# A change to a kernel

A Trainium2 kernel in Tile for eight cores. Each change is traced through the code before it is run; then its result is given, and at the end why.

## The inputs

From the reference program:

~~~python
kernel_name = 'mk_sandwich_d1_jaxref_r8_28b76e'
_drawn_inputs = setup_float32
def setup_float32(seed: int=0):
    np.random.seed(seed)
    _w = jnp.asarray
    def _L0_attn_setup():
        import jax, jax.numpy as jnp
        import numpy as np
        N_HEAD = 32
        ROPE_BASE = 10000.0
        def _rope_cos_sin(T, n_elem, dtype):
            theta = 1.0 / ROPE_BASE ** (jnp.arange(0, n_elem, 2, dtype=dtype) / n_elem)
            seq_idx = jnp.arange(T, dtype=dtype)
            idx_theta = jnp.outer(seq_idx, theta)
            idx_theta2 = jnp.concatenate([idx_theta, idx_theta], axis=-1)
            return (jnp.cos(idx_theta2), jnp.sin(idx_theta2))
        def _apply_rope(x, cos, sin):
            d2 = x.shape[-1] // 2
            rot = jnp.concatenate([-x[..., d2:], x[..., :d2]], axis=-1)
            return x * cos + rot * sin
        key = jax.random.key(0)
        k1, k2, k3, k4 = jax.random.split(key, 4)
        B, T, C = (1, 256, 512)
        s_in = 1.0 / np.sqrt(C)
        return {'x': jax.random.normal(k1, (B, T, C), jnp.float32), 'w_attn': jax.random.normal(k2, (3 * C, C), jnp.float32) * s_in, 'w_proj': jax.random.normal(k3, (C, C), jnp.float32) * s_in, 'adapter_wte': jax.random.normal(k4, (10, C), jnp.float32), 'gating': jnp.ones((1,), jnp.float32)}
    _L0_attn_in = _L0_attn_setup()
    def _L0_ffn_setup():
        import jax, jax.numpy as jnp
        import numpy as np
        D = 512
        F = 1376
        B, S = (4, 256)
        key = jax.random.key(0)
        k_x, k_g, k_u, k_d = jax.random.split(key, 4)
        scale = 0.02
        return {'x': jax.random.normal(k_x, (B, S, D), dtype=jnp.float32), 'W_gate': jax.random.normal(k_g, (F, D), dtype=jnp.float32) * scale, 'W_up': jax.random.normal(k_u, (F, D), dtype=jnp.float32) * scale, 'W_down': jax.random.normal(k_d, (D, F), dtype=jnp.float32) * scale}
    _L0_ffn_in = _L0_ffn_setup()
    _d = {'L0_attn_x': _L0_attn_in['x'], 'L0_attn_w_attn': _L0_attn_in['w_attn'], 'L0_attn_w_proj': _L0_attn_in['w_proj'], 'L0_attn_adapter_wte': _L0_attn_in['adapter_wte'], 'L0_attn_gating': _L0_attn_in['gating'], 'L0_ffn_W_gate': _L0_ffn_in['W_gate'], 'L0_ffn_W_up': _L0_ffn_in['W_up'], 'L0_ffn_W_down': _L0_ffn_in['W_down']}
    _x0 = _d['L0_attn_x']
    _d['L0_attn_x'] = jax.random.normal(jax.random.fold_in(jax.random.key(0), 1), (2, 1024, 512), dtype=_x0.dtype)
    del _x0
    return _d
def setup_float32(seed=0):
    import zlib
    import numpy as np
    out = dict(_drawn_inputs(seed))
    spreads = {}
    factors = {}
    for name, (base, spread) in spreads.items():
        noise = np.random.default_rng([zlib.crc32(name.encode()), seed]).standard_normal(out[name].shape)
        drawn = base * np.exp(spread * noise) if base else spread * noise
        out[name] = jnp.asarray(drawn.astype(out[name].dtype))
    for name, factor in factors.items():
        out[name] = (out[name] * factor).astype(out[name].dtype)
    return out
def setup_inputs():
    return {k: jnp.asarray(v).astype(jnp.bfloat16) for k, v in setup_float32(0).items()}
~~~

## The kernel

This version passes the check below.

~~~python
from contextlib import ExitStack
import numpy as np
import ml_dtypes
import concourse.bass as bass
from concourse import mybir
BF = mybir.dt.bfloat16
F32 = mybir.dt.float32
ACTF = mybir.ActivationFunctionType
ALU = mybir.AluOpType
AX = mybir.AxisListType
T = 1024
C = 512
HD = 16
NH = 8
AT = 10
FH = 688
EXCH = [(0, 512), (512, 512)]
GQ = 256
def input_shard_spec():
    return {
        "L0_attn_w_proj": (("core_a", "core_b", "hbm"), None),
        "L0_ffn_W_gate": ("core_a", ("core_b", "hbm")),
        "L0_ffn_W_up": ("core_a", ("core_b", "hbm")),
        "L0_ffn_W_down": (("core_a", "core_b", "hbm"), None),
    }
def _constants():
    bf = ml_dtypes.bfloat16
    theta = 1.0 / 10000.0 ** (np.arange(0, HD, 2, dtype=np.float32) / HD)
    ang = np.outer(np.arange(T, dtype=np.float32), theta)
    ang = np.concatenate([ang, ang], axis=1).T
    cos = np.tile(np.cos(ang), (NH, 1)).astype(bf)
    sin = np.tile(np.sin(ang), (NH, 1)).astype(bf)
    rot = np.zeros((128, 128), np.float32)
    for h in range(NH):
        for d in range(8):
            rot[h * HD + d + 8, h * HD + d] = -1.0
            rot[h * HD + d, h * HD + d + 8] = 1.0
    p = np.arange(128)
    pos = p // HD
    head = 4 * (pos // 2 % 2) + 2 * (pos // 4) + pos % 2
    small = np.zeros((128, 32), np.float32)
    for m in range(4):
        small[:, 24 + m] = pos % 4 == m
    for h in range(NH):
        small[:, 8 + h] = head == h
        small[:80, 16 + h] = p[:80] // AT == h
    small[:, 2] = 1e-5
    small[:, 3] = -0.5
    sq = np.concatenate([np.eye(128), rot], axis=1).astype(bf)
    return np.concatenate([cos, sin], axis=1), sq, small
def kernel(tc, ins, outs):
    nc = tc.nc
    pid = nc.partition_id()
    batch = pid // 4
    hg = pid % 4
    trig_np, sq_np, small_np = _constants()
    trig_d = nc.inline_tensor(trig_np, name="trig")
    sq_d = nc.inline_tensor(sq_np, name="sqc")
    small_d = nc.inline_tensor(small_np, name="smallc")
    x = ins["L0_attn_x"]
    w_attn = ins["L0_attn_w_attn"]
    w_proj = ins["L0_attn_w_proj"]
    wte = ins["L0_attn_adapter_wte"]
    gating = ins["L0_attn_gating"]
    Wg = ins["L0_ffn_W_gate"]
    Wu = ins["L0_ffn_W_up"]
    Wd = ins["L0_ffn_W_down"]
    out = outs[0]
    groups = [list(range(8))]
    V, G, A, PE = nc.vector, nc.gpsimd, nc.scalar, nc.tensor
    ET = mybir.EngineType
    st = ExitStack()
    with st:
        cst = st.enter_context(tc.sbuf_pool(name="cst", bufs=1))
        wk = st.enter_context(tc.sbuf_pool(name="wk", bufs=2))
        pS = st.enter_context(tc.psum_pool(name="pS", bufs=2))
        pY = st.enter_context(tc.psum_pool(name="pY", bufs=1))
        pM = st.enter_context(tc.psum_pool(name="pM", bufs=3))
        st.enter_context(tc.manual_schedule(engines={ET.PE, ET.Activation, ET.DVE, ET.SP, ET.Pool}))
        def ctile(shape, dt, name):
            return cst.tile(shape, dt, name=name)
        xres = [ctile([128, C], BF, f"xres{e}") for e in range(2)]
        def load_x(e, eng):
            eng.dma_start(out=xres[e][:], in_=x[:, bass.ds(pid * 64 + 512 * e, 64), :])
        def load_w(i, eng):
            rows = w_attn[bass.ds(hg * 128 + i * C, 128), :]
            eng.dma_start(out=wat[:, i, :], in_=rows)
        sq = ctile([128, 256], BF, "sq")
        small = ctile([128, 32], F32, "small")
        wat = ctile([128, 3, C], BF, "wat")
        trig = ctile([128, 2, T], BF, "trig")
        trig_src = trig_d[:, :].rearrange("p (a t) -> p a t", a=2)
        wte8 = ctile([80, C], BF, "wte8")
        gt = ctile([80, 1], BF, "gt")
        wpn = ctile([64, C], BF, "wpn")
        wdn = ctile([64, 2 * FH], BF, "wdn")
        wdl = ctile([64, 96], BF, "wdl")
        wgu = ctile([128, 2, 6, 128], BF, "wgu")
        load_x(0, nc.sync)
        nc.scalar.dma_start(out=sq[:], in_=sq_d[:, :])
        load_w(0, nc.scalar)
        load_x(1, nc.sync)
        load_w(1, nc.scalar)
        load_w(2, nc.sync)
        nc.gpsimd.dma_start(out=small[:], in_=small_d[:, :])
        nc.scalar.dma_start(out=trig[:, :, 0:512], in_=trig_src[:, :, 0:512])
        nc.sync.dma_start(out=wpn[:], in_=w_proj[:, :])
        nc.sync.dma_start(out=wdn[:], in_=Wd[:, :])
        nc.sync.dma_start(out=wdl[:].rearrange("p (a f) -> p a f", a=2),
                          in_=Wd[:, :].rearrange("p (a f) -> p a f", a=2)[:, :, 640:688])
        for i, w in enumerate((Wg, Wu)):
            nc.sync.dma_start(out=wgu[:, i, 0:5, :], in_=w[0:640, :].rearrange("(t p) c -> p t c", p=128))
            nc.sync.dma_start(out=wgu[0:48, i, 5, :], in_=w[640:688, :])
        nc.sync.dma_start(out=trig[:, :, 512:T], in_=trig_src[:, :, 512:T])
        nc.gpsimd.dma_start(out=wte8[:], in_=wte[None, :, :].broadcast_to([NH, AT, C]))
        nc.gpsimd.dma_start(out=gt[:], in_=gating[None, :].broadcast_to([80, 1]))
        xTr = [ctile([128, 8, 4, 64], BF, f"xTr{e}") for e in range(2)]
        wpdall = ctile([128, 8, 15, 64], BF, "wpdall")
        wgall = ctile([128, 8, 2, FH], BF, "wgall")
        rcs = [ctile([128, 8, nq // 8], BF, f"rc{e}") for e, (q0, nq) in enumerate(EXCH)]
        oalls = [[ctile([128, 8, C], BF, "oall0")], [ctile([128, 8, 256], BF, f"oall1{k}") for k in range(2)]]
        shared = [t[:] for t in xTr + [wpdall, wgall] + rcs + oalls[0] + oalls[1]]
        cx = st.enter_context(tc.collective(replica_groups=groups, shared_outs=shared, sems=len(shared)))
        sems = dict(zip([ap.tensor.name for ap in shared], cx.sems))
        incs = {}
        def send(dst, dst_ap, src, **pattern):
            k = dst[:].tensor.name
            incs[k] = cx.remote_dma_broadcast_einops(dst_ap, src, remote_sem=sems[k], **pattern)
        def arrive(dst):
            k = dst[:].tensor.name
            cx.wait_inc(sems[k], incs[k], acquire=[dst[:]])
        A2A = dict(rearrange="R p (S t) -> S p R t")
        AG = dict(repeat="R p f -> S p R f")
        ident = sq[:, 0:128]
        rotT = sq[:, 128:256]
        mhalf = small[:, 3:4]
        wm = ctile([128, 256], BF, "wm")
        V.memset(wm[:], 0.0)
        avb = ctile([80, NH, HD + 1], BF, "avb")
        G.memset(avb[:], 0.0)
        zero = wm[:, 0:128]
        va = ctile([128, 8, NH, 32], BF, "va")
        G.memset(va[:], 1.0)
        wpd = ctile([128, 15, 64], BF, "wpd")
        V.memset(wpd[96:128, 14, :], 0.0)
        junk = ctile([128, 8], BF, "junk")
        A.activation(junk[:], wm[:, 0:8], ACTF.Exp)
        ps = pM.tile([128, 256], F32, name="ps_warm", tag="m")
        for i in range(20):
            PE.matmul(ps[:], wm[:, 0:128], wm[:], start=True, stop=True)
        ycur = {0: pY.tile([128, 2, 256], F32, name="y")}
        started = set()
        def warm(k):
            if ycur:
                ((g, y),) = ycur.items()
            else:
                g, y = None, pY.tile([128, 2, 256], F32, name="y")
            for i in range(k):
                PE.matmul(y[:, 0, :], zero, wm[:], start=g not in started, stop=True, skip_group_check=True)
        def rstd_of(rs, var, n, p=128):
            V.tensor_scalar(rs, var, 1e-5, None, ALU.add)
            G.tensor_tensor(rs, rs, mhalf[0:p, :].broadcast_to([p, n]), ALU.pow)
        waT = ctile([128, 3, 4, 128], BF, "waT")
        def attn_weight(i):
            ps = pM.tile([128, 4, 128], BF, name="ps_wa", tag="m")
            for cc in range(4):
                o = ps[:, cc, :]
                if i < 2:
                    o = o.rearrange("p (r h e) -> p h r e", r=2, h=2)
                PE.transpose(o, wat[:, i, cc * 128:(cc + 1) * 128], ident)
            A.copy(waT[:, i, :, :], ps[:])
        xTs = [ctile([128, 2, 4, 4, 64], BF, f"xTs{e}") for e in range(2)]
        qk = ctile([128, 2, T], BF, "qk")
        kT = ctile([128, 4, T], BF, "kT")
        def stat_rows(src, n):
            s6 = wk.tile([128, 6], F32, name="s6", bufs=4)
            mv = wk.tile([128, 2], F32, name="mvt", bufs=4)
            rs = wk.tile([128, 1], F32, name="rst", bufs=4)
            V.bn_stats(s6[0:n, :], src)
            V.bn_aggr(mv[0:n, :], s6[0:n, :])
            rstd_of(rs[0:n, :], mv[0:n, 1:2], 1, n)
            return mv, rs
        def tokens(e, mv, rs):
            xn = wk.tile([128, C], BF, name="xn")
            V.tensor_scalar(xn[:], xres[e][:], mv[:, 0:1], rs[:], ALU.subtract, ALU.mult)
            for b in range(2):
                ps = pM.tile([128, 4, 64], BF, name="ps_xt", tag="m")
                for cc in range(4):
                    PE.transpose(ps[:, cc, :], xn[64 * b:64 * b + 64, cc * 128:(cc + 1) * 128],
                                 ident[64 * b:64 * b + 64, 64 * b:64 * b + 64])
                (A.copy if b else V.tensor_copy)(
                    xTs[e][:, b, :, :, :], ps[:, None, :, :].broadcast_to([128, 4, 4, 64]))
            send(xTr[e], xTr[e][:].rearrange("p r a t -> p r (a t)"), xTs[e][:].rearrange("p b s a t -> p (b s a t)"),
                 **A2A)
        def quarter(qt, act=False):
            copy = A.copy if act else V.tensor_copy
            xr, r0 = xTr[qt // 2], 4 * (qt % 2)
            sl = slice(qt * 256, qt * 256 + 256)
            ps = pM.tile([128, 2, 256], F32, name="ps_qk", tag="m")
            for i in range(2):
                for cc in range(4):
                    PE.matmul(ps[:, i, :], waT[:, i, cc, :], xr[:, r0:r0 + 4, cc, :], start=cc == 0, stop=cc == 3)
                if i == 0 and not act:
                    yield
            yield
            raw = wk.tile([128, 2, 256], BF, name="raw")
            copy(raw[:], ps[:])
            t1 = wk.tile([128, 2, 256], BF, name="t1")
            t2 = wk.tile([128, 2, 256], BF, name="t2")
            V.tensor_tensor(t1[:], raw[:], trig[:, 0:1, sl].broadcast_to([128, 2, 256]), ALU.mult)
            yield
            ps = pM.tile([128, 2, 256], F32, name="ps_rot", tag="m")
            PE.matmul(ps[:].rearrange("p i t -> p (i t)"), rotT, raw[:].rearrange("p i t -> p (i t)"), start=True,
                      stop=True)
            yield
            V.tensor_tensor(t2[:], ps[:], trig[:, 1:2, sl].broadcast_to([128, 2, 256]), ALU.mult)
            V.tensor_tensor(qk[:, :, sl], t1[:], t2[:], ALU.add)
            for m in range(4):
                V.tensor_scalar(kT[:, m, sl], qk[:, 1, sl], small[:, 24 + m:25 + m], None, ALU.mult)
            yield
            ps = pM.tile([128, 2, NH, HD], F32, name="ps_v", tag="m")
            for t in range(2):
                for cc in range(4):
                    for b in range(2):
                        PE.matmul(ps[64 * b:64 * b + 64, t, :, :], xr[:, r0 + 2 * t + b, cc, :], waT[:, 2, cc, :],
                                  start=cc == 0, stop=cc == 3)
            yield
            copy(va[:, qt * 2:qt * 2 + 2, :, 0:HD], ps[:])
            yield
        akb = ctile([128, NH, AT], BF, "akb")
        def adapter():
            wteT = ctile([128, 4, 80], BF, "wteT")
            ps = pM.tile([128, 4, 80], BF, name="ps_wte", tag="m")
            for cc in range(4):
                PE.transpose(ps[:, cc, :], wte8[:, cc * 128:(cc + 1) * 128], ident[0:80, 0:80])
            A.copy(wteT[:], ps[:])
            yield
            hmg = ctile([80, NH], F32, "hmg")
            V.tensor_scalar(hmg[:], small[0:80, 16:24], gt[:], None, ALU.mult)
            V.tensor_copy(avb[:, :, HD], small[0:80, 16:24])
            ps = pM.tile([128, 512], F32, name="ps_ak", tag="m")
            for cc in range(4):
                PE.matmul(ps[:, 0:AT], waT[:, 1, cc, :], wteT[:, cc, 0:AT], start=cc == 0, stop=cc == 3)
            V.tensor_tensor(akb[:], ps[:, None, 0:AT].broadcast_to([128, NH, AT]),
                            small[:, 8:16].unsqueeze(2).broadcast_to([128, NH, AT]), ALU.mult)
            ps = pM.tile([128, 512], F32, name="ps_av", tag="m")
            for cc in range(4):
                PE.matmul(ps[0:80, 0:128], wteT[:, cc, :], waT[:, 2, cc, :], start=cc == 0, stop=cc == 3)
            V.tensor_tensor(avb[:, :, 0:HD], ps[0:80, 0:128].rearrange("p (h d) -> p h d", h=NH),
                            hmg[:].unsqueeze(2).broadcast_to([80, NH, HD]), ALU.mult)
            yield
        wgT = ctile([128, 2, FH], BF, "wgT")
        wgl = ctile([128, 4, 2, 2, 48], BF, "wgl")
        def chunk_in(c):
            if c < 10:
                f0 = (c // 5) * FH + (c % 5) * 128
                return wdn[:, f0:f0 + 128]
            return wdl[:]
        def wpd_part():
            ps = pM.tile([128, 16, 64], BF, name="ps_wpd", tag="m")
            for cc in range(4):
                PE.transpose(ps[:, cc, :], wpn[:, cc * 128:(cc + 1) * 128], ident[0:64, 0:64])
            for c in range(11):
                np_ = 128 if c < 10 else 96
                PE.transpose(ps[0:np_, 4 + c, :], chunk_in(c), ident[0:64, 0:64])
            V.tensor_copy(wpd[:, 0:14, :], ps[:, 0:14, :])
            V.tensor_copy(wpd[0:96, 14, :], ps[0:96, 14, :])
            send(wpdall, wpdall[:].rearrange("p r a b -> p r (a b)"), wpd[:].rearrange("p a b -> p (a b)"), **AG)
        def wgu_part():
            for i in range(2):
                ps = pM.tile([128, FH], BF, name="ps_wg", tag="m")
                for c in range(6):
                    k = 128 if c < 5 else 48
                    PE.transpose(ps[:, c * 128:c * 128 + k], wgu[0:k, i, c, :], ident[0:k, 0:k])
                yield
                V.tensor_copy(wgT[:, i, :], ps[:])
            send(wgall, wgall[:].rearrange("p r a b -> p r (a b)"), wgT[:].rearrange("p a b -> p (a b)"), **AG)
            yield
        def ffn_arrive():
            arrive(wpdall)
            arrive(wgall)
            G.tensor_copy(wgl[:].rearrange("p g u b f -> p (g u) b f"),
                          wgall[:, :, :, 640:688].rearrange("p (b g) u f -> p (g u) b f", b=2))
        yTs = [ctile([128, nq], BF, f"yT{e}") for e, (q0, nq) in enumerate(EXCH)]
        def width(g, j):
            return GQ if j <= 2 * g else 128
        def scores(g, j, hf):
            n = width(g, j)
            qs = g * GQ + GQ - n
            s = pS.tile([128, 2, 2, 256], F32, name="s")
            for eo in range(2):
                for r in range(2):
                    rr = 64 * r
                    PE.matmul(s[:, r, eo, 0:n], kT[rr:rr + 64, 2 * hf + eo, j * 128:(j + 1) * 128],
                              qk[rr:rr + 64, 0, qs:qs + n], start=eo == 0, stop=True, skip_group_check=True)
            return s
        def expo(g, j, hf, s):
            n = width(g, j)
            pt = wk.tile([128, 4, 256], BF, name="pt", bufs=6)
            A.activation(pt[:, :, 0:n], s[:, :, :, 0:n].rearrange("p a b n -> p (a b) n"), ACTF.Exp, scale=0.25)
            if j >= 2 * g:
                d = pt[:, :, 0:128]
                G.affine_select(d, d, pattern=[[0, 4], [1, 128]], compare_op=ALU.is_ge, fill=0.0, base=0,
                                channel_multiplier=-1)
            return pt
        def adapter_part(g):
            sa = pM.tile([128, 512], F32, name="sa", tag="m")
            PE.matmul(sa[0:80, 0:GQ], akb[:], qk[:, 0, g * GQ:g * GQ + GQ], start=True, stop=True)
            pa = wk.tile([80, GQ], BF, name="pa")
            A.activation(pa[:], sa[0:80, 0:GQ], ACTF.Exp, scale=float(1.0 / np.sqrt(C)))
            yield
            ya = pM.tile([128, 2, NH, HD + 1], F32, name="ya", tag="m")
            for u in range(2):
                PE.matmul(ya[:, u, :, :].rearrange("p h d -> p (h d)"), pa[:, u * 128:u * 128 + 128],
                          avb[:].rearrange("p h d -> p (h d)"), start=u == 0, stop=True, skip_group_check=True)
            yield
            rda = wk.tile([128, 2, NH], F32, name="rda")
            V.reciprocal(rda[:], ya[:, :, :, HD])
            V.tensor_tensor(yad[g][:].rearrange("p u h d -> p (u h) d"),
                            ya[:, :, :, 0:HD].rearrange("p u h d -> p (u h) d"),
                            rda[:].rearrange("p u h -> p (u h)").unsqueeze(2).broadcast_to([128, 2 * NH, HD]),
                            ALU.mult)
            yield
        def av(g, j, hf, pt):
            n = width(g, j)
            if g not in ycur:
                ycur[g] = pY.tile([128, 2, GQ], F32, name="y")
            y = ycur[g]
            started.add(g)
            for r in range(4):
                PE.matmul(y[32 * r:32 * r + 32, hf, GQ - n:GQ], va[:, j, 4 * hf + r, :], pt[:, r, 0:n],
                          start=j == 0 and hf == 0, stop=True, skip_group_check=True)
        yraw, yad = {}, {}
        def finish_y(g):
            q0 = g * GQ
            if g < 3:
                yield 1
            raw = yraw.pop(g)
            yp = pM.tile([128, 2, NH, 32], BF, name="yp", tag="m")
            for u in range(2):
                for hf in range(2):
                    PE.transpose(yp[:, u, 4 * hf:4 * hf + 4, :].rearrange("p r d -> p (r d)"),
                                 raw[:, hf, u * 128:u * 128 + 128], ident)
            rd = wk.tile([128, 2, NH], F32, name="rd")
            yy = wk.tile([128, 2, NH, HD], BF, name="yy")
            V.reciprocal(rd[:], yp[:, :, :, HD])
            V.tensor_tensor(yy[:].rearrange("p u h d -> p (u h) d"),
                            yp[:, :, :, 0:HD].rearrange("p u h d -> p (u h) d"),
                            rd[:].rearrange("p u h -> p (u h)").unsqueeze(2).broadcast_to([128, 2 * NH, HD]),
                            ALU.mult)
            V.tensor_tensor(yy[:], yy[:], yad.pop(g)[:], ALU.add)
            if g == 3:
                warm(10)
            yield 1
            ps = pM.tile([128, 2, 128], BF, name="ps_yt", tag="m")
            for u in range(2):
                PE.transpose(ps[:, u, :], yy[:, u, :, :].rearrange("p h d -> p (h d)"), ident)
            for e, (e0, nq) in enumerate(EXCH):
                if e0 <= q0 < e0 + nq:
                    V.tensor_copy(yTs[e][:, q0 - e0:q0 - e0 + GQ], ps[:].rearrange("p u n -> p (u n)"))
                    if q0 + GQ == e0 + nq:
                        send(rcs[e], rcs[e][:], yTs[e][:], **A2A)
                        if g == 3:
                            warm(8)
                        tails.append(layer_tail(e))
            yield
        prog = {}
        def layer_tail(e):
            q0, nq = EXCH[e]
            t = nq // 8
            n = 2 * t
            fin = e == 1
            if not fin:
                yield 2
                ffn_arrive()
            arrive(rcs[e])
            rc = rcs[e]
            ps = pM.tile([128, 512], F32, name="ps_pr", tag="m")
            for cc in range(4):
                for b in range(2):
                    PE.matmul(ps[b * t:(b + 1) * t, :], rc[:, 4 * b + cc, :], wpdall[:, :, cc, :],
                              start=cc == 0, stop=cc == 3)
            mv, rs = stat_rows(ps[0:n, :], n)
            yield 1
            x1 = wk.tile([128, C], F32, name="x1")
            V.scalar_tensor_tensor(x1[:], ps[:], rs[:], xres[e][:], ALU.mult, ALU.add)
            shift = wk.tile([128, 1], F32, name="shift")
            V.tensor_tensor(shift[:], mv[:, 0:1], rs[:], ALU.mult)
            mv, rs = stat_rows(x1[0:n, :], n)
            yield 1
            if fin:
                warm(20)
            x1s = wk.tile([128, C], F32, name="x1s")
            G.tensor_tensor(x1s[:], x1[:], shift[:].broadcast_to([128, C]), ALU.subtract)
            xm = wk.tile([128, C], BF, name="xm")
            V.tensor_scalar(xm[0:n, :], x1[0:n, :], mv[0:n, 0:1], rs[0:n, :], ALU.subtract, ALU.mult)
            yield 1
            if not fin:
                yield 1
            ps = pM.tile([128, 4, 128], BF, name="ps_xt2", tag="m")
            for cc in range(4):
                PE.transpose(ps[:, cc, 0:n], xm[0:n, cc * 128:(cc + 1) * 128], ident[0:n, 0:n])
            x2T = wk.tile([128, 4, 128], BF, name="x2T")
            V.tensor_copy(x2T[:, :, 0:n], ps[:, :, 0:n])
            if fin:
                warm(5)
            yield 1
            hT = wk.tile([128, 11, 128], BF, name="hT")
            def gate_up(c0, ps, gus=(0, 1)):
                ncn = min(2, 11 - c0)
                np_ = 128 if c0 < 10 else 96
                for gu in gus:
                    for ci in range(ncn):
                        c = c0 + ci
                        for cc in range(4):
                            if c < 10:
                                f0 = (c % 5) * 128
                                lhs = wgall[:, cc + 4 * (c // 5), gu, f0:f0 + 128]
                            else:
                                lhs = wgl[:, cc, gu, :, :].rearrange("p b f -> p (b f)")
                            PE.matmul(ps[0:np_, gu, ci, 0:n], lhs, x2T[:, cc, 0:n], start=cc == 0, stop=cc == 3)
            def silu(c0, ps):
                ncn = min(2, 11 - c0)
                np_ = 128 if c0 < 10 else 96
                sg = wk.tile([128, 2, 128], F32, name="sg")
                A.activation(sg[0:np_, 0:ncn, 0:n], ps[0:np_, 0, 0:ncn, 0:n], ACTF.Silu)
                V.tensor_tensor(hT[0:np_, c0:c0 + ncn, 0:n], sg[0:np_, 0:ncn, 0:n], ps[0:np_, 1, 0:ncn, 0:n], ALU.mult)
            def silu_act(c0, ps):
                ncn = min(2, 11 - c0)
                np_ = 128 if c0 < 10 else 96
                th = wk.tile([128, 2, 128], BF, name="th")
                A.activation(th[0:np_, 0:ncn, 0:n], ps[0:np_, 0, 0:ncn, 0:n], ACTF.Tanh, scale=0.5)
                return th
            def silu_dve(c0, ps, th):
                ncn = min(2, 11 - c0)
                np_ = 128 if c0 < 10 else 96
                sg = wk.tile([128, 2, 128], F32, name="sg")
                V.scalar_tensor_tensor(sg[0:np_, 0:ncn, 0:n], th[0:np_, 0:ncn, 0:n], 1.0, ps[0:np_, 0, 0:ncn, 0:n],
                                       ALU.add, ALU.mult)
                V.scalar_tensor_tensor(hT[0:np_, c0:c0 + ncn, 0:n], sg[0:np_, 0:ncn, 0:n], 0.5,
                                       ps[0:np_, 1, 0:ncn, 0:n], ALU.mult, ALU.mult)
            def down(c0, ps):
                for c in range(c0, min(11, c0 + 2)):
                    np_ = 128 if c < 10 else 96
                    PE.matmul(ps[0:n, :], hT[0:np_, c, 0:n], wpdall[0:np_, :, 4 + c, :], start=c == 0, stop=c == 10)
            def gu_tile():
                return pM.tile([128, 2, 2, 128], F32, name="ps_gu", tag="m")
            if fin:
                pd = pY.tile([128, 512], F32, name="y")
                for c0 in range(0, 14, 2):
                    if c0 < 11:
                        pg = gu_tile()
                        gate_up(c0, pg)
                        silu(c0, pg)
                    if c0 >= 4:
                        down(c0 - 4, pd)
                    yield
                down(10, pd)
                ps = pd
            else:
                old = None
                for c0 in range(0, 11, 2):
                    pg = gu_tile()
                    gate_up(c0, pg, (0,))
                    if old:
                        silu_dve(*old)
                    yield
                    gate_up(c0, pg, (1,))
                    old = (c0, pg, silu_act(c0, pg))
                    yield
                silu_dve(*old)
                yield
                ps = pM.tile([128, 512], F32, name="ps_dn", tag="m")
                for c0 in range(0, 11, 2):
                    down(c0, ps)
                    prog[e] = "down" if c0 < 10 else "done"
                    yield
            mv, rs = stat_rows(ps[0:n, :], n)
            yield
            fn = wk.tile([128, C], F32, name="fn")
            ot = ctile([n, C], BF, f"ot{e}")
            cuts = [(0, 256), (256, 512)] if fin else [(0, 512)]
            for k, (c0, c1) in enumerate(cuts):
                V.tensor_scalar(fn[:, c0:c1], ps[:, c0:c1], mv[:, 0:1], rs[:], ALU.subtract, ALU.mult)
                V.tensor_tensor(ot[:, c0:c1], fn[:, c0:c1], x1s[:, c0:c1], ALU.add)
                send(oalls[e][k], oalls[e][k][:], ot[:, c0:c1], **AG)
            yield 3
            for k, (c0, c1) in enumerate(cuts):
                arrive(oalls[e][k])
                for b in range(2):
                    nc.sync.dma_start(out=out[b, q0:q0 + nq, c0:c1].rearrange("(s i) c -> i s c", s=8),
                                      in_=oalls[e][k][b * t:(b + 1) * t, :, :])
            yield
        mv0, rs0 = stat_rows(xres[0][:], 128)
        attn_weight(0)
        mv1, rs1 = stat_rows(xres[1][:], 128)
        warm(6)
        tokens(0, mv0, rs0)
        attn_weight(1)
        warm(4)
        tokens(1, mv1, rs1)
        attn_weight(2)
        wpd_part()
        ada = adapter()
        next(ada)
        warm(4)
        arrive(xTr[0])
        qa, qb = quarter(0, True), quarter(1, True)
        for q in (qa, qb, qa, qa, qa, qb, qb, qa):
            next(q)
        chunks = [(g, j, hf) for g in range(4) for j in range(2 * g + 2) for hf in range(2)]
        first = {g: chunks.index((g, 0, 0)) for g in range(4)}
        last = {g: max(i for i, c in enumerate(chunks) if c[0] == g) for g in range(4)}
        ready = {0, 1}
        def rest():
            arrive(xTr[1])
            yield from wgu_part()
            for qt in range(2, 4):
                yield from quarter(qt)
                ready.add(qt)
        adq, fins, tails, base = [], [], [], [rest()]
        now = [0]
        held = {}
        def step(q):
            while q:
                if held.get(id(q[0]), 0) > now[0]:
                    return False
                try:
                    held[id(q[0])] = now[0] + (next(q[0]) or 0)
                    return True
                except StopIteration:
                    held.pop(id(q.pop(0)), None)
            return False
        def begin(g):
            yraw[g] = wk.tile([128, 2, GQ], BF, name="yraw")
            yad[g] = wk.tile([128, 2, NH, HD], BF, name="yad")
            adq.append(adapter_part(g))
        def ahead(i):
            if i >= len(chunks):
                return
            g = chunks[i][0]
            if i == first[g] and g:
                while g not in ready:
                    step(base)
                begin(g)
            ss[i] = scores(*chunks[i])
        def late(k):
            if k < 0:
                return
            g, j, hf = chunks[k]
            av(g, j, hf, pts.pop(k))
            if k == last[g]:
                V.tensor_copy(yraw[g][:], ycur.pop(g)[:])
                fins.append(finish_y(g))
        def first_tasks():
            next(ada)
            begin(0)
            yield
            next(qa)
            next(qb)
            next(qb)
            yield
            next(qb)
            yield
        ss, pts = {}, {}
        base.insert(0, first_tasks())
        ahead(0)
        pts[0] = expo(*chunks[0], ss.pop(0))
        for i in range(0, len(chunks) + 2, 2):
            ahead(i + 1)
            for k in (i, i + 1):
                if k and k < len(chunks):
                    pts[k] = expo(*chunks[k], ss.pop(k))
            late(i - 2)
            late(i - 1)
            if i == 0:
                step(base)
            step(adq)
            done = step(fins)
            done = step(tails) or step(base) or done
            done = step(base) or step(tails) or done
            if ycur and (i < 8 or not done):
                warm(5 if i == 0 else 3 if i < 8 else 1)
            ahead(i + 2)
            now[0] += 1
        def drain(q, k=99):
            while k and step(q):
                now[0] += 4
                k -= 1
        now[0] += 4
        drain(fins)
        last_tail = [tails.pop()]
        while prog.get(0) is None:
            drain(tails, 1)
        drain(last_tail, 1)
        while prog[0] != "done":
            drain(tails, 1)
        drain(last_tail, 1)
        drain(tails, 1)
        drain(last_tail, 2)
        drain(tails, 1)
        drain(last_tail, 3)
        while tails or last_tail:
            drain(tails, 1)
            drain(last_tail, 1)
~~~

## The check

Each version is built for the chip and then run in the instruction-level simulator with its race detector on. The run must end, and the outputs must be finite and agree with the reference within bounds. A version can fail by a data race, a semaphore race, a deadlock, NaN or inf, wrong values, a read of memory that it has not written, or a refusal by the build. The simulator fills memory that was never written with NaN and refuses most reads of bytes that still belong to an earlier tile. Tile gives a tile its slot at its first write; tiles of one tag take their slots in the order in which the code first writes them, while other ready work may be reordered; a deadlock over slots is found when the kernel is built.

## Change 1, to the kernel above

~~~diff
--- before.py
+++ after.py
@@ -16,6 +16,7 @@
 FH = 688
 EXCH = [(0, 512), (512, 512)]
 GQ = 256
+SAFE = 300.0
 def input_shard_spec():
     return {
         "L0_attn_w_proj": (("core_a", "core_b", "hbm"), None),
@@ -171,6 +172,7 @@
             A.copy(waT[:, i, :, :], ps[:])
         xTs = [ctile([128, 2, 4, 4, 64], BF, f"xTs{e}") for e in range(2)]
         qk = ctile([128, 2, T], BF, "qk")
+        mqk = ctile([128, 2, 5], F32, "mqk")
         kT = ctile([128, 4, T], BF, "kT")
         def stat_rows(src, n):
             s6 = wk.tile([128, 6], F32, name="s6", bufs=4)
@@ -217,6 +219,7 @@
             V.tensor_tensor(qk[:, :, sl], t1[:], t2[:], ALU.add)
             for m in range(4):
                 V.tensor_scalar(kT[:, m, sl], qk[:, 1, sl], small[:, 24 + m:25 + m], None, ALU.mult)
+            V.tensor_reduce(mqk[:, :, qt + 1], qk[:, :, sl], AX.X, ALU.max, apply_absolute_value=True)
             yield
             ps = pM.tile([128, 2, NH, HD], F32, name="ps_v", tag="m")
             for t in range(2):
@@ -243,6 +246,8 @@
                 PE.matmul(ps[:, 0:AT], waT[:, 1, cc, :], wteT[:, cc, 0:AT], start=cc == 0, stop=cc == 3)
             V.tensor_tensor(akb[:], ps[:, None, 0:AT].broadcast_to([128, NH, AT]),
                             small[:, 8:16].unsqueeze(2).broadcast_to([128, NH, AT]), ALU.mult)
+            V.tensor_reduce(mqk[:, 1, 0:1], ps[:, 0:AT], AX.X, ALU.max, apply_absolute_value=True)
+            G.tensor_scalar(mqk[:, 1, 0:1], mqk[:, 1, 0:1], float(4.0 / np.sqrt(C)), None, ALU.mult)
             ps = pM.tile([128, 512], F32, name="ps_av", tag="m")
             for cc in range(4):
                 PE.matmul(ps[0:80, 0:128], wteT[:, cc, :], waT[:, 2, cc, :], start=cc == 0, stop=cc == 3)
@@ -331,6 +336,82 @@
                 PE.matmul(y[32 * r:32 * r + 32, hf, GQ - n:GQ], va[:, j, 4 * hf + r, :], pt[:, r, 0:n],
                           start=j == 0 and hf == 0, stop=True, skip_group_check=True)
         yraw, yad = {}, {}
+        safe = {}
+        def guard(e):
+            b2 = wk.tile([128, 3], F32, name="b2")
+            V.tensor_reduce(b2[:, 0:1], mqk[:, 0, 2 * e + 1:2 * e + 3], AX.X, ALU.max)
+            V.tensor_reduce(b2[:, 1:2], mqk[:, 1, 0:2 * e + 3], AX.X, ALU.max)
+            V.tensor_scalar(b2[:, 2:3], b2[:, 0:1], b2[:, 1:2], 1e30, ALU.mult, ALU.min)
+            yield
+            ps = pM.tile([128, 512], F32, name="ps_gd", tag="m")
+            PE.matmul(ps[0:1, 0:NH], b2[:, 2:3], small[:, 8:16], start=True, stop=True)
+            yield
+            top = wk.tile([1, 1], F32, name="top")
+            ok = ctile([1, 1], mybir.dt.int32, f"ok{e}")
+            V.tensor_reduce(top[:], ps[0:1, 0:NH], AX.X, ALU.max)
+            V.tensor_scalar(ok[:], top[:], SAFE, None, ALU.is_le)
+            yield
+            safe[e] = nc.values_load(ok[:], engines=[ET.PE, ET.Activation, ET.DVE, ET.Pool], min_val=0, max_val=1)
+            yield
+        def exact(e):
+            for u in range(EXCH[e][1] // 128):
+                qt = EXCH[e][0] // 128 + u
+                q = slice(qt * 128, qt * 128 + 128)
+                K = qt * 128 + 128
+                yx = wk.tile([128, NH, HD + 1], F32, name="yx")
+                for h in range(NH):
+                    r, m = h // 2 % 2, 2 * (h // 4) + h % 2
+                    rows = slice(64 * r, 64 * r + 64)
+                    sp = pS.tile([128, T], F32, name="sp", tag="s")
+                    sx = wk.tile([128, T], F32, name="sx")
+                    for k0 in range(0, K, 512):
+                        k1 = min(K, k0 + 512)
+                        PE.matmul(sp[:, k0:k1], qk[rows, 0, q], kT[rows, m, k0:k1], start=True, stop=True)
+                    V.tensor_copy(sx[:, 0:K], sp[:, 0:K])
+                    d = sx[:, K - 128:K]
+                    G.affine_select(d, d, pattern=[[-1, 128]], compare_op=ALU.is_ge, fill=-3e38, base=0,
+                                    channel_multiplier=1)
+                    mx = wk.tile([128, 1], F32, name="mx")
+                    V.tensor_reduce(mx[:], sx[:, 0:K], AX.X, ALU.max)
+                    V.tensor_scalar(mx[:], mx[:], -0.25, None, ALU.mult)
+                    px = wk.tile([128, T], BF, name="px")
+                    A.activation(px[:, 0:K], sx[:, 0:K], ACTF.Exp, bias=mx[:], scale=0.25)
+                    pp = pS.tile([128, 8, 128], BF, name="pp", tag="s")
+                    for j in range(qt + 1):
+                        PE.transpose(pp[:, j, :], px[:, j * 128:j * 128 + 128], ident)
+                    pt = wk.tile([128, 8, 128], BF, name="ptx")
+                    V.tensor_copy(pt[:, 0:qt + 1, :], pp[:, 0:qt + 1, :])
+                    yo = pS.tile([128, 32], F32, name="yo", tag="s")
+                    for j in range(qt + 1):
+                        PE.matmul(yo[:], pt[:, j, :], va[:, j, h, :], start=j == 0, stop=j == qt)
+                    V.tensor_copy(yx[:, h, :], yo[:, 0:HD + 1])
+                rx = wk.tile([128, NH], F32, name="rx")
+                V.reciprocal(rx[:], yx[:, :, HD])
+                V.tensor_tensor(yx[:, :, 0:HD], yx[:, :, 0:HD], rx[:].unsqueeze(2).broadcast_to([128, NH, HD]), ALU.mult)
+                sa = pS.tile([128, NH, AT], F32, name="sax", tag="s")
+                PE.matmul(sa[:].rearrange("p h a -> p (h a)"), qk[:, 0, q], akb[:].rearrange("p h a -> p (h a)"),
+                          start=True, stop=True)
+                ma = wk.tile([128, NH], F32, name="ma")
+                V.tensor_reduce(ma[:], sa[:], AX.X, ALU.max)
+                da = wk.tile([128, NH, AT], F32, name="da")
+                V.tensor_tensor(da[:], sa[:], ma[:].unsqueeze(2).broadcast_to([128, NH, AT]), ALU.subtract)
+                pa = wk.tile([128, NH * AT], BF, name="pax")
+                A.activation(pa[:], da[:].rearrange("p h a -> p (h a)"), ACTF.Exp, scale=float(1.0 / np.sqrt(C)))
+                pq = pS.tile([128, 128], BF, name="pq", tag="s")
+                PE.transpose(pq[0:80, :], pa[:], ident)
+                pat = wk.tile([80, 128], BF, name="pat")
+                V.tensor_copy(pat[:], pq[0:80, :])
+                ya = pS.tile([128, NH, HD + 1], F32, name="yax", tag="s")
+                PE.matmul(ya[:].rearrange("p h d -> p (h d)"), pat[:], avb[:].rearrange("p h d -> p (h d)"),
+                          start=True, stop=True)
+                V.reciprocal(rx[:], ya[:, :, HD])
+                za = wk.tile([128, NH, HD], F32, name="za")
+                V.tensor_tensor(za[:], ya[:, :, 0:HD], rx[:].unsqueeze(2).broadcast_to([128, NH, HD]), ALU.mult)
+                yb = wk.tile([128, NH, HD], BF, name="yb")
+                V.tensor_tensor(yb[:], yx[:, :, 0:HD], za[:], ALU.add)
+                pz = pS.tile([128, 128], BF, name="pz", tag="s")
+                PE.transpose(pz[:], yb[:].rearrange("p h d -> p (h d)"), ident)
+                V.tensor_copy(yTs[e][:, u * 128:u * 128 + 128], pz[:])
         def finish_y(g):
             q0 = g * GQ
             if g < 3:
@@ -359,6 +440,8 @@
                 if e0 <= q0 < e0 + nq:
                     V.tensor_copy(yTs[e][:, q0 - e0:q0 - e0 + GQ], ps[:].rearrange("p u n -> p (u n)"))
                     if q0 + GQ == e0 + nq:
+                        with tc.If(safe[e] < 1):
+                            exact(e)
                         send(rcs[e], rcs[e][:], yTs[e][:], **A2A)
                         if g == 3:
                             warm(8)
@@ -518,6 +601,7 @@
             for qt in range(2, 4):
                 yield from quarter(qt)
                 ready.add(qt)
+            yield from guard(1)
         adq, fins, tails, base = [], [], [], [rest()]
         now = [0]
         held = {}
@@ -562,6 +646,7 @@
             yield
             next(qb)
             yield
+            yield from guard(0)
         ss, pts = {}, {}
         base.insert(0, first_tasks())
         ahead(0)
~~~

### Trace

1. Hunks in order.
 - `SAFE = 300.0`, a constant.
 - `mqk` [128,2,5] F32, SBUF, single buffer.
 - `quarter`: a DVE max-abs reduce of `qk[:, :, sl]` into `mqk[:, :, qt + 1]`.
 - `adapter`: a DVE reduce of PSUM into `mqk[:, 1, 0:1]`, then a Pool scale of it.
 - `guard(e)`: tile `b2`, PSUM `ps_gd` (tag m), `top`, `ok{e}`, register load into `safe[e]`.
 - `exact(e)`: attention recomputed with a row maximum; PSUM tag s, new wk tags, writes `yTs[e]`.
 - `finish_y`: `with tc.If(safe[e] < 1)` before the send.
 - `guard(1)` at the end of `rest`, `guard(0)` at the end of `first_tasks`.

2. Is every `mqk` byte written before `guard` reads it? `guard(0)` reads `mqk[:, 0, 1:3]` and `mqk[:, 1, 0:3]`; `guard(1)` reads `[:, 0, 3:5]` and `[:, 1, 0:5]`. Element [0,0] is never written and never read. With act=True a quarter yields after the QK matmul, t1, rot, kT plus reduce, V matmul and copy. The list `(qa, qb, qa, qa, qa, qb, qb, qa)` gives `qa` five steps, past its reduce, and `qb` three. In `first_tasks`, `next(ada)` writes column 0, and the first `next(qb)` is step four, which holds qb's reduce. `yield from guard(0)` follows both. For e=1, `guard(1)` follows `quarter(2)` and `quarter(3)` in `rest`. All sources precede in code, and Tile adds the DVE/Pool waits.

3. Operand legality. The reduce takes [128,2,256] to [128,2], F32 out, maximum, so it accumulates no low-precision sum. The Pool scale touches SBUF only. `V.tensor_scalar(b2[:, 2:3], b2[:, 0:1], b2[:, 1:2], 1e30, ...)` has one pointer scalar starting on the input's quadrant. The matmul has lhsT `b2[:, 2:3]` [128,1] and rhs `small[:, 8:16]` [128,8], both F32, output [1,8]. `ok` is int32 from `is_le`, value 0 or 1, in SBUF. `exact` uses Pool only for `affine_select` on `sx`, in SBUF. Transposes write BF PSUM from BF inputs: `pp` from `px`, `pq` from `pax`, `pz` from `yb`. These are legal by the printed shapes.

4. PSUM space: tag s is 4096 bytes, two banks, two slots. `sp` [128,1024] F32 is also 4096, and its two 512-column matmuls each start in their own bank. `pp` is 8·128·2 = 2048 bytes, one bank. Other tag s tiles are smaller. The total stays 4 + 1 + 3 = 8 banks.

5. SBUF: new wk tiles, two buffers each: `sx` 8 KiB, `px` 4, `ptx` 4, the rest about 3. The printed cst tiles come to about 118 KiB and the older wk tiles about 47. The sum is near 185 KiB against roughly 208, well clear.

6. Is `safe[e]` set when `finish_y` looks it up at trace time? Trip i=0 steps base three times, finishing the older part of `first_tasks`; i=2 and i=4 run the four steps of `guard(0)`. `last[1]` is 11, so `finish_y(1)` is queued at i=12, yields 1 there, makes `yp` at i=14 and reaches the If at i=16. `safe[0]` exists.

7. For e=1: by the end of i=10's two base steps, 13 have run. `ahead(12)` then forces base until `ready.add(2)`, which runs on into quarter 3's first yield. Six quarter 3 steps remain: two at i=12, two at i=14, one at i=16 (the new tail takes the other call), one at i=18. The second call of i=18 adds 3 to `ready` and does guard's first step. i=20, 22 and 24 give the matmul, the compare and the load. `ahead(24)` at i=22 finds 3 ready. `finish_y(3)` reaches its If after i=40, so `safe[1]` exists.

8. Can `ps_gd`, held over a yield, starve tag m of its three slots? `guard(1)` writes it at i=20 just after the tail has written `ps_pr`; two are live. The g=2 adapter used i=12, 14, 16 and is finished; g=3's starts at i=24. At i=22 the tail reads `ps_pr`, then guard reads `ps_gd`. No fourth tile appears. For `guard(0)`: its matmul is the first base step of i=4, and the second step of i=4 reads it. Adapter 0's `ya`, written at i=2, is read at i=4 before base. No cycle forms.

9. Can `exact`'s tag s tiles collide with live scores? At `step(fins)` of i=16, chunks 16 and 17 have been popped by `expo`, and `ahead(i + 2)` comes after. No `s` tile awaits a later read. At the final drain no chunk remains. Inside `exact`, `sp`, `pp`, `yo` alternate over two slots; each is copied out by DVE before the tile two later is written. `ptx`, `pax`, `sax`, `yax` are separate names from live `pt`, `pa`, `sa`, `ya`. No slot wait points forward.

10. The If: the register is loaded on PE, Activation, DVE and Pool, exactly the engines the body uses. SP is under the manual schedule but absent from the list; the body issues nothing there. Whether the builder wants a register on SP too is not shown, nor is the return form of `values_load`. `yTs[e]` is written by the unconditional copy, optionally again by `exact`, and then sent, so the send reads initialised bytes on both paths.

11. Which path runs? After layer norm and weights scaled by 1/√512, q and k components are near unit variance. Maxima over 512 queries and 1024 keys are about 3.2 to 3.5, so 16 products per head give about 160 to 190. Column 0 is about 2·0.18, never the maximum. That is below 300, so `ok` is 1 and `exact` is skipped; the values stay those of the fast path.

12. Were it taken, is `exact` right? Fast scores put head 4hf+2r+eo at rows 64r and mask 2hf+eo; `r, m = h // 2 % 2, 2 * (h // 4) + h % 2` inverts that. `affine_select` keeps query ≥ key on the last 128 columns. `yb` is token by (h d), and its transpose matches `yTs`. Correct as printed.

13. Weighing: no certain fault was found. The riskiest new access is the runtime If over pS slots shared with scores; the `ss.pop(k)` in the `expo` line before `step(fins)` closes it. What remains is builder acceptance of the If within the manual schedule. The forecast is a pass.

Verdict before the run: it passes the check (chance of passing: 73 in 100).

### Result

The version passed the check.

## Why change 1 passed

A near version deadlocked:

~~~text
concourse.bass_interp.DeadlockException: Deadlock detected!
Tile yo_828 (needed by I-827, BassTileConditionalBlock from kernel.py::442) is waiting for a slot of tag 'y' of pool 'pY' (bufs=1); all of that tag's slots are held by y_727.
If the tiles on a line above must be live at the same time, raise bufs= for their tag or give some of them another tag.
Core 0, ins I-1576, InstRemoteDMABroadcastHostgenTriggerAnt from kernel.py::129 deadlocked waiting for instruction I-1575, InstTensorCopy from kernel.py::413 to complete in instruction I-1576
[cut]
~~~

From that version to this one (the hunks that bear on the fault; 3 others are left out):

~~~diff
--- before.py
+++ after.py
@@ -359,9 +359,9 @@
                 q = slice(qt * 128, qt * 128 + 128)
                 K = qt * 128 + 128
-                yo = pY.tile([128, NH, 32], F32, name="yo", tag="y")
+                yx = wk.tile([128, NH, HD + 1], F32, name="yx")
                 for h in range(NH):
                     r, m = h // 2 % 2, 2 * (h // 4) + h % 2
                     rows = slice(64 * r, 64 * r + 64)
-                    sp = pS.tile([128, T], F32, name="s")
+                    sp = pS.tile([128, T], F32, name="sp", tag="s")
                     sx = wk.tile([128, T], F32, name="sx")
                     for k0 in range(0, K, 512):
@@ -377,16 +377,17 @@
                     px = wk.tile([128, T], BF, name="px")
                     A.activation(px[:, 0:K], sx[:, 0:K], ACTF.Exp, bias=mx[:], scale=0.25)
-                    pp = pM.tile([128, 8, 128], BF, name="pp", tag="m")
+                    pp = pS.tile([128, 8, 128], BF, name="pp", tag="s")
                     for j in range(qt + 1):
                         PE.transpose(pp[:, j, :], px[:, j * 128:j * 128 + 128], ident)
                     pt = wk.tile([128, 8, 128], BF, name="ptx")
                     V.tensor_copy(pt[:, 0:qt + 1, :], pp[:, 0:qt + 1, :])
+                    yo = pS.tile([128, 32], F32, name="yo", tag="s")
                     for j in range(qt + 1):
-                        PE.matmul(yo[:, h, :], pt[:, j, :], va[:, j, h, :], start=j == 0, stop=j == qt)
+                        PE.matmul(yo[:], pt[:, j, :], va[:, j, h, :], start=j == 0, stop=j == qt)
+                    V.tensor_copy(yx[:, h, :], yo[:, 0:HD + 1])
                 rx = wk.tile([128, NH], F32, name="rx")
-                yx = wk.tile([128, NH, HD], F32, name="yx")
-                V.reciprocal(rx[:], yo[:, :, HD])
-                V.tensor_tensor(yx[:], yo[:, :, 0:HD], rx[:].unsqueeze(2).broadcast_to([128, NH, HD]), ALU.mult)
-                sa = pM.tile([128, NH, AT], F32, name="sax", tag="m")
+                V.reciprocal(rx[:], yx[:, :, HD])
+                V.tensor_tensor(yx[:, :, 0:HD], yx[:, :, 0:HD], rx[:].unsqueeze(2).broadcast_to([128, NH, HD]), ALU.mult)
+                sa = pS.tile([128, NH, AT], F32, name="sax", tag="s")
                 PE.matmul(sa[:].rearrange("p h a -> p (h a)"), qk[:, 0, q], akb[:].rearrange("p h a -> p (h a)"),
                           start=True, stop=True)
~~~

It could most easily have broken over PSUM slots inside `with tc.If(safe[e] < 1):`. Tile schedules that block as one unit, so a slot it needs must not be held by a tile whose last reader comes after it.

For e=0 the If is traced at trip i=16. The g=2 accumulator from `pY` has been live since `late(12)` at i=14 and stays in use through `late(23)` at i=24. `pY` has `bufs=1`. The near version put `yo` there: `yo = pY.tile([128, NH, 32], F32, name="yo", tag="y")`. Its message says that `yo_828`, needed by `BassTileConditionalBlock`, waits for tag 'y', all held by `y_727`, likely that g=2 tile. Its later `av` matmuls and `yraw` copy follow the block, so neither side can go on. The stuck send is a consequence.

The passing line is `yo = pS.tile([128, 32], F32, name="yo", tag="s")`, copied per head into `yx` in SBUF. `pS` is free there: chunks 16 and 17 have been taken by `ss.pop(k)` before `step(fins)`, and `ahead(i + 2)` comes after. Within `exact` each tag s tile is read out before the slot is needed again. The rule comes from the message and the code.

On a chip. No chip run of this version is shown, and a pass in the simulator leaves that open.

The trace in hindsight. Step 9 decided it: no `s` tile is live across the If, and `exact` now draws PSUM from `pS` alone.

Two false steps. Step 5 counts low: by the printed shapes the older wk tiles come to about 50 KiB, not 47, and the smaller new ones to about 4, not 3, so the sum is near 189 KiB, still clear of 208. Step 8 says of `guard(0)` that "its matmul is the first base step of i=4, and the second step of i=4 reads it". Base runs three steps at i=0 and two per trip after, so the matmul is the second base step of i=2, and the first of i=4 reads it. `ya` and `ps_gd` are then live together, two of three slots, so the closing stands.

The pass settles step 10's doubts on the If and `values_load`. Step 11's range is an estimate; the result does not show which arm ran (not run separately).

To carry over. When a conditional block is added in Tile, list the PSUM tiles first written before it and last used after it, and check that no tag allocated inside needs a slot that one of them holds.
